# A change to a kernel

A Trainium2 kernel in raw Bass. Each change is traced through the code before it is run; then its result is given, and at the end why.

## The inputs

From the reference program:

~~~python
kernel_name = 'mk_vit_tower_cls_d1_tok_img1024_r4_9b51c9'
~~~

The reference program's inputs, by name, type and shape:

~~~text
x: float32 [16, 64, 256, 4]
cls_tok: float32 [1, 1, 256]
L0_tok_Wq_w: float32 [64, 64]
L0_tok_Wq_b: float32 [64]
L0_tok_Wk_w: float32 [64, 64]
L0_tok_Wk_b: float32 [64]
L0_tok_Wv_w: float32 [64, 64]
L0_tok_Wv_b: float32 [64]
L0_tok_w_bias: float32 [256, 256]
L0_tok_out_w: float32 [256, 256]
L0_tok_out_b: float32 [256]
L0_tok_ln_g: float32 [256]
L0_tok_ln_b: float32 [256]
L0_tok_local_mask: bool [256, 256]
L0_attn_W_in: float32 [256, 256]
L0_attn_b_in: float32 [256]
L0_attn_W_r: float32 [256, 256]
L0_attn_b_r: float32 [256]
L0_attn_W_i: float32 [256, 256]
L0_attn_b_i: float32 [256]
L0_attn_W_out: float32 [256, 256]
L0_attn_b_out: float32 [256]
L0_attn_log_a: float32 [256]
L0_ffn_Wfc_s: float32 [256, 1024]
L0_ffn_bfc_s: float32 [1024]
L0_ffn_Wproj_s: float32 [1024, 256]
L0_ffn_bproj_s: float32 [256]
L0_ffn_Wr: float32 [256, 8]
L0_ffn_Wfc: float32 [8, 256, 1024]
L0_ffn_bfc: float32 [8, 1024]
L0_ffn_Wproj: float32 [8, 1024, 256]
L0_ffn_bproj: float32 [8, 256]
~~~

## The kernel

This version passes the check below. Parts that the changes do not touch are left out, as marked.

~~~python
import concourse.bass as bass
from concourse import mybir
from contextlib import ExitStack
def vit_tower(nc, x, cls_tok, w_proj, bias_t, mask_t, out_w, ln_g, ln_b, w_in, w_r, w_i,
              w_out, b_in, b_r, b_i, b_out, log_a, w_route, fc_w, fc_b, pj_w, pj_b, out):
    F32, F32R, I32, U32, U8 = (mybir.dt.float32, mybir.dt.float32r, mybir.dt.int32,
                               mybir.dt.uint32, mybir.dt.uint8)
    ALU, ACT, AX = mybir.AluOpType, mybir.ActivationFunctionType, mybir.AxisListType
    P = 128
    NIMG, C, LH = x.shape
    H = w_proj.shape[1]
    L = LH // H
    D = C
    M = H * D
    LT, FT = L // P, M // P
    KA = C + 1
    NE = w_route.shape[1]
    HID = fc_w.shape[2]
    HT = HID // P
    BLK = L
    TOK = NIMG * L + 1
    SEQ = L + 1
    CLS_ROW = NIMG * SEQ
    TAIL_ROW = CLS_ROW + 1
    LIST_BLKS = (TOK + BLK - 1) // BLK + 1
    LIST = LIST_BLKS * BLK
    DUMP = NE * LIST
    SBLK = NIMG + 1
    MIN_BLKS = 2
    MAX_BLK = 2 * TOK // BLK + MIN_BLKS * NE
    FIRST_E, GATE_DIFF, GATE2, OUT_ROW = M, M + 1, M + 2, M + 3
    W = M + 4
    EPS = 1e-5
    BIG = 3e38
    v_rows = nc.dram_tensor("v_rows", (DUMP + 2 * P, W), F32, kind="Internal").ap()
    ctx = ExitStack()
    with ctx:
        memory = ctx
        def sb(name, shape, dt=F32):
            return memory.enter_context(nc.sbuf_tensor(name, shape, dt))
        def sem(name):
            return ctx.enter_context(nc.semaphore(name))
        def ps(name, shape):
            return ctx.enter_context(nc.psum_tensor(name, shape, F32))
        ident = sb("ident", [P, P])
        ones_pp = sb("ones_pp", [P, P])
        before = sb("before", [P, P])
# ... lines 48 to 63 left out
        W1H = [sb(f"w1h{i}", [P, FT, HID], F32R) for i in range(2)]
        W1L = [sb(f"w1l{i}", [P, FT, HID], F32R) for i in range(2)]
        W2H = [sb(f"w2h{i}", [P, HT, M], F32R) for i in range(2)]
        W2L = [sb(f"w2l{i}", [P, HT, M], F32R) for i in range(2)]
# ... lines 68 to 70 left out
        G_SLOTS = 4
        g_act = sb("g_act", [P, G_SLOTS, BLK])
        GH = sb("GH", [P, HT, BLK], F32R)
        GL = sb("GL", [P, HT, BLK], F32R)
        XH = [sb(f"xh{i}", [P, FT, BLK], F32R) for i in range(2)]
        XL = [sb(f"xl{i}", [P, FT, BLK], F32R) for i in range(2)]
        yb = sb("yb", [P, 2, M])
        run = sb("run", [P, NE])
# ... lines 79 to 96 left out
        ends_i = sb("ends_i", [P, NE], I32)
# ... lines 98 to 102 left out
        CXH = sb("CXH", [P, FT, 2], F32R)
        CXL = sb("CXL", [P, FT, 2], F32R)
        c_h1 = sb("c_h1", [1, M])
        c_y = sb("c_y", [1, M])
# ... lines 107 to 127 left out
        X = [sb(f"x{i}", [KA, LH]) for i in range(2)]
        E = sb("E", [P, LT, 2 * M])
        tanh_q = sb("tanh_q", [P, LT, M])
        XR = [sb(f"xr{i}", [P, LT, M]) for i in range(2)]
        rden = sb("rden", [P, LT, M])
        Y = sb("Y", [P, LT, M])
        YT = sb("YT", [P, FT, L])
        H0 = [sb(f"h0_{i}", [P, LT, M]) for i in range(2)]
        H1 = [sb(f"h1_{i}", [P, LT, M]) for i in range(2)]
        U = sb("U", [P, LT, M])
        V = [sb(f"v{i}", [P, LT, W]) for i in range(2)]
        UTH = sb("UTH", [P, FT, L], F32R)
        UTL = sb("UTL", [P, FT, L], F32R)
        TR = sb("TR", [P, FT, L])
        TI = sb("TI", [P, FT, L])
        A = sb("A", [P, FT, L])
        S = sb("S", [P, FT, L])
        HS = sb("HS", [P, FT, L])
# ... lines 146 to 165 left out
        CV = sb("CV", [P, W])
# ... lines 167 to 169 left out
        R = sb("R", [P, 2, W])
        info = sb("info", [P, 2, 4])
# ... lines 172 to 179 left out
        ps_t = ps("ps_t", [P, FT, L])
# ... lines 181 to 186 left out
        fc_loop = [ps_proj[:, 0, :], ps_proj[:, 2, :]]
        y_loop = [ps_nd[:, 0, 0:M], ps_nd[:, 1, 0:M]]
# ... lines 189 to 194 left out
        ones_in_x, base_stored = sem("ones_in_x"), sem("base_stored")
# ... lines 196 to 220 left out
        expert_done = sem("expert_done")
        bounds_ready, ends_ready, where_ready = sem("bounds_ready"), sem("ends_ready"), sem("where_ready")
        count_dve, tails_stored = sem("count_dve"), sem("tails_stored")
        rows_loaded, info_read, pt_ready, xh_ready, xl_ready = (
            sem("rows_loaded"), sem("info_read"), sem("pt_ready"), sem("xh_ready"), sem("xl_ready"))
        fc_ready, gelu_done, gh_done, gl_done = (sem("fc_ready"), sem("gelu_done"), sem("gh_done"),
                                                 sem("gl_done"))
        y_ps, y_done, yt_done, sum_done = sem("y_ps"), sem("y_done"), sem("yt_done"), sem("sum_done")
        info_done, added = sem("info_done"), sem("added")
        cls_base, cls_out = sem("cls_base"), sem("cls_out")
        lnb_loaded, lines, route_w = sem("lnb_loaded"), sem("lines"), sem("route_w")
        lg_copied, lg_done, mask_done, dif_done = (sem("lg_copied"), sem("lg_done"),
                                                   sem("mask_done"), sem("dif_done"))
        seconds_stored = sem("seconds_stored")
        run_ready, sel_done = sem("run_ready"), sem("sel_done")
        carried, hx_done = sem("carried"), sem("hx_done")
        cls_row1, cls_s = sem("cls_row1"), sem("cls_s")
        DEPTH = 5
        PEEL = DEPTH + DEPTH % 2
        def steps(step):
            def over(eng):
                for t in range(PEEL):
                    step(t, t % 2)
                with eng.Fori(PEEL // 2, NIMG // 2) as pair:
                    step(pair * 2, 0)
                    step(pair * 2 + 1, 1)
                for t in range(NIMG, NIMG + DEPTH - 1):
                    step(t, t % 2)
            return over
        def live(n):
            return not isinstance(n, int) or 0 <= n < NIMG
        def after(eng, semaphore, value):
            if not isinstance(value, int) or value > 0:
                eng.wait_ge(semaphore, value)
        def at_most(value, limit):
            return min(value, limit) if isinstance(value, int) else value
        CONSTS = 14
        CLS_MASK, CLS_ROUTE, ROUTE = 16, 28, 16
        def dve_wait(dve, semaphore, value, use="dve"):
            dve.wait_ge(semaphore, value)
            if not isinstance(value, int):
                dve.memset(carrier[use][:], 0.0)
        def pool_wait(pool, semaphore, value, use="pool"):
            pool.wait_ge(semaphore, value)
            if not isinstance(value, int):
                half = minus_half[0:1, 0:1]
                return pool.tensor_tensor(carrier[use][:], half, half, ALU.add)
        def flat(buf):
            return buf[:].rearrange("p a b -> p (a b)")
        def over_lt(a):
            return a[:].unsqueeze(1).to_broadcast([P, LT, a.shape[1]])
        def over_e(a):
            return a.unsqueeze(2).to_broadcast([P, LT, NE])
        W_LOADS = 5
        GATE_W = (w_r, w_i, w_in)
        halves = ((0, 0), (1, 0), (0, 1))
        def store_base(sp, n):
            sp.wait_ge(sum_done, n + 1)
            dst = out[bass.ds(n * SEQ + 1, L), :].rearrange("(a p) m -> p a m", p=P)
            sp.dma_start(dst, yb[:]).then_inc(base_stored, 16)
        def mixer_sync(sp):
            def load_x(n, par):
                after(sp, proj_ready, LT * (n - 1))
                sp.dma_start(X[par][0:C, :], x[n]).then_inc(x_loaded[par], 16)
# ... lines 285 to 310 left out
            def step(t, par):
                if live(t) and not (isinstance(t, int) and t < 2):
                    load_x(t, par)
                if live(t - 5):
                    store_base(sp, t - 5)
            return step
        def experts_sync(sp):
            def rows(b):
                return v_rows[bass.ds(b * BLK, BLK), :].rearrange("(p a) m -> p a m", a=2)
            def load_rows(b, source):
                after(sp, pt_ready, b)
                after(sp, info_read, b)
                sp.dma_start(R[:], rows(source)).then_inc(rows_loaded, 16)
            store_base(sp, NIMG - 1)
            sp.wait_ge(ends_ready, 1)
            for e in range(NE):
                end = sp.value_load(ends_i[0:1, e:e + 1], min_val=e * LIST, max_val=e * LIST + TOK)
                sp.dma_start(v_rows[bass.ds(end, BLK), :].rearrange("(p a) m -> p a m", a=2),
                             tail_rows[:]).then_inc(tails_stored, 16)
            sp.wait_ge(tails_stored, 16 * NE)
            sp.wait_ge(cls_scattered, 32)
            for i in range(2):
                sp.wait_ge(scattered[i], 16 * 2 * LT * (NIMG // 2))
            load_rows(0, 0)
            sp.wait_ge(cls_base, 1)
            sp.dma_start(out[CLS_ROW:CLS_ROW + 1, :], c_y[:]).then_inc(base_stored, 16)
            sp.wait_ge(where_ready, 1)
            end = sp.value_load(bounds[0:1, NE:NE + 1], min_val=MIN_BLKS * NE,
                                max_val=MAX_BLK)
            with sp.Fori(1, end) as b:
                source = sp.value_load(where_i[0:1, bass.ds(b, 1)], min_val=0,
                                       max_val=NE * LIST_BLKS - 1)
                load_rows(b, source)
            sp.wait_ge(pt_ready, end)
            sp.wait_ge(info_read, end)
            sp.dma_start(R[:], rows(0)).then_inc(rows_loaded, 16)
            sp.wait_ge(added, end * 32 + 32)
            sp.wait_ge(rows_loaded, end * 16 + 16)
            sp.dma_start(c_y[:], out[CLS_ROW:CLS_ROW + 1, :]).then_inc(cls_out, 16)
            sp.wait_ge(cls_out, 16)
            first_rows = out[0:NIMG * SEQ, :].rearrange("(n s) m -> n s m", s=SEQ)[:, 0, :]
            sp.dma_start(first_rows.rearrange("(a n) m -> a n m", a=1),
                         c_y[:].unsqueeze(1).to_broadcast([1, NIMG, M])).then_inc(cls_out, 16)
            sp.wait_ge(cls_out, 32)
            sp.wait_ge(base_stored, 16 * (NIMG + 1))
        def expert_of(w, g):
            if isinstance(g, int):
                return w[g]
            return w[bass.ds(g, 1)].rearrange("a c n -> (a c) n")
        def fc_of(g):
            return expert_of(fc_w, g).rearrange("(k p) n -> p k n", p=P)
        def pj_of(g):
            return expert_of(pj_w, g).rearrange("(j p) m -> p j m", p=P)
        def load_stage(pool, g):
            if not isinstance(g, int) or g > 0:
                pool_wait(pool, w_split, g, "stage")
            pool.dma_start(stage1[:], fc_of(g)).then_inc(staged, 16)
            pool.dma_start(stage2[:], pj_of(g)).then_inc(staged, 16)
        def load_high(pool, g, i):
            if not isinstance(g, int) or g > 1:
                pool_wait(pool, expert_done, g - 1, "set")
            pool.dma_start(W1H[i][:], fc_of(g)).then_inc(high_loaded, 16)
            pool.dma_start(W2H[i][:], pj_of(g)).then_inc(high_loaded, 16)
            pool.dma_start(fcb[i][:], expert_of(fc_b, g)).then_inc(biases_loaded[i], 16)
            pool.dma_start(pjb[i][:], expert_of(pj_b, g).to_broadcast([P, M])
                           ).then_inc(biases_loaded[i], 16)
        PARTS = 4
        def split_low(pool, g, i, part=None):
            if part in (None, 0):
                pool.wait_ge(staged, g * 32 + 32)
                pool.wait_ge(high_loaded, g * 32 + 32)
            for q in range(PARTS) if part is None else (part,):
                stage, high, low = ((stage1, W1H, W1L), (stage2, W2H, W2L))[q * 2 // PARTS]
                n = 2 * FT * HID // PARTS
                cols = slice((q % (PARTS // 2)) * n, (q % (PARTS // 2) + 1) * n)
                last = pool.tensor_tensor(flat(low[i])[:, cols], flat(stage)[:, cols],
                                          flat(high[i])[:, cols].bitcast(F32), ALU.subtract)
            if part in (None, PARTS - 1):
                last.then_inc(w_split, 1)
        def inv_std(pool, i, n):
            pool.wait_ge(mv_done[i], LT * (n + 1))
            pool.tensor_tensor(ve[i][:], mv[i][:, :, 1], eps[:], ALU.add).then_inc(ve_done[i], 1)
            pool.wait_ge(ve_done[i], n + 1)
            after(pool, [hn_done, u_ready, v_ready][i], LT * n)
            pool.tensor_tensor(rstd[i][:], ve[i][:], minus_half[:], ALU.pow
                               ).then_inc(rstd_done[i], 1)
        def scatter(pool, source, where_to, semaphore):
            pool.indirect_dma_start(out=v_rows, out_offset=bass.IndirectOffsetOnAxis(
                ap=where_to, axis=0), in_=source, in_offset=None).then_inc(semaphore, 16)
        def mixer_pool(pool):
# ... lines 401 to 424 left out
            def cls_inv_std(i, count):
                pool.wait_ge(cls_dve, count)
                pool.tensor_tensor(c_ve[i][:, 0:1], c_mv[i][:, 1:2], eps[0:1, 0:1], ALU.add
                                   ).then_inc(cls_pool, 1)
                pool.wait_ge(cls_pool, 2 * i + 1)
                pool.tensor_tensor(c_rs[i][:, 0:1], c_ve[i][:, 0:1], minus_half[0:1, 0:1], ALU.pow
                                   ).then_inc(cls_pool, 1)
# ... lines 432 to 436 left out
            for i in range(3):
                pool.tensor_tensor(gates_l[i][:], gates_raw[i], gates_h[i][:].bitcast(F32),
                                   ALU.subtract).then_inc(gate_w_split, 1)
            def step(t, par):
                if live(t - 3):
                    inv_std(pool, 2, t - 3)
                if live(t - 1):
# ... lines 444 to 446 left out
                    if isinstance(n, int) and n == 0:
                        pool.wait_ge(w_loaded, 16 * W_LOADS)
                        pool.wait_ge(lnb_loaded, 16)
                    for i, (bc, semaphore, done) in enumerate((
                            (lng_bc, (hn_done, LT * (n + 1)), hg_done),
                            (lnb_bc, (hg_done, n + 1), h0_done))):
# ... lines 453 to 480 left out
        def experts_pool(pool):
            load_stage(pool, 2)
            def add_rows(b):
                pool.wait_ge(carried, b * 2 + 1)
                pool_wait(pool, added, b * 32 + 32).then_inc(carried, 1)
                pool.wait_ge(carried, b * 2 + 2)
                pool_wait(pool, y_done, b * 2 + (2 * SBLK + 2), "y").then_inc(carried, 1)
                for a in range(2):
                    pool.indirect_dma_start(
                        out=out, out_offset=bass.IndirectOffsetOnAxis(ap=rows_to[:, a:a + 1],
                                                                      axis=0),
                        in_=yb[:, a, :], in_offset=None, compute_op=ALU.add).then_inc(added, 16)
            def expert(g, i, first, end, prefetch):
                if prefetch:
                    load_high(pool, g + 1, 1 - i)
                add_rows(first)
                if prefetch:
                    split_low(pool, g + 1, 1 - i)
                if prefetch == 2:
                    load_stage(pool, g + 2)
                with pool.Fori(first + 1, end) as b:
                    add_rows(b)
            def limits(g):
                first = pool.value_load(bounds[0:1, bass.ds(g - 1, 1)], min_val=0,
                                        max_val=MAX_BLK - MIN_BLKS)
                end = pool.value_load(bounds[0:1, bass.ds(g, 1)], min_val=MIN_BLKS,
                                      max_val=MAX_BLK)
                return first, end
            pool.wait_ge(bounds_ready, 1)
            pool.wait_ge(base_stored, 16 * (NIMG + 1))
            pool.tensor_tensor(carrier["start"][:], minus_half[0:1, 0:1], minus_half[0:1, 0:1],
                               ALU.add).then_inc(carried, 1)
            with pool.Fori(0, NE // 2 - 1) as pair:
                for i in (1, 0):
                    g = pair * 2 + (2 - i)
                    expert(g, i, *limits(g), 2)
            expert(NE - 1, 1, *limits(NE - 1), 1)
            expert(NE, 0, *limits(NE), 0)
        def split_product(pe, dst, w, cols, x, width=None):
            parts = [(a, b, k) for a, b in halves for k in range(FT)]
            for q, (a, b, k) in enumerate(parts):
                rhs = x[b][:, k, :] if width is None else x[b][:, k, 0:width]
                last = pe.matmul(dst, w[a][:, k, cols], rhs, start=(q == 0),
                                 stop=(q == len(parts) - 1))
            return last
        def fc(pe, b, i, j, xs, banks):
            if j >= len(banks):
                pe.wait_ge(gelu_done, b * HT + (j - len(banks) + 1))
            split_product(pe, banks[j % len(banks)], (W1H[i], W1L[i]), slice(j * P, (j + 1) * P), xs
                          ).then_inc(fc_ready, 1)
        def project_hidden(pe, b, i, j, banks):
            pe.wait_ge(gl_done, b * HT + (j + 1))
            for a in range(2):
                for q, (g, w) in enumerate(((GH, W2H), (GH, W2L), (GL, W2H))):
                    last = pe.matmul(banks[a], g[:, j, a * P:(a + 1) * P], w[i][:, j, :],
                                     start=(j == 0 and q == 0), stop=(j == HT - 1 and q == 2))
                if j == HT - 1:
                    last.then_inc(y_ps, 1)
        LAG = 3
        def mixer_tensor(pe):
            def columns(row, dst):
                for k in range(FT):
                    for c in range(2):
                        last = pe.matmul(dst[:, 2 * k + c:2 * k + c + 1],
                                         row[0:1, k * P:(k + 1) * P], ones_pp[0:1, 0:1],
                                         start=True, stop=True)
                return last
            def cls_a():
                pe.wait_ge(consts, CONSTS)
                pe.wait_ge(cls_dve, 3)
                columns(c_u, ps_ip[:, 0, :]).then_inc(cls_pe, 1)
                pe.wait_ge(gate_w_split, 6)
                pe.wait_ge(cls_dve, 4)
                for i in range(3):
                    for e in range(FT):
                        dst = ps_ri[:, i // 2, ((i % 2) * FT + e) * 2:((i % 2) * FT + e) * 2 + 2]
                        last = split_product(pe, dst, (gates_h[i], gates_l[i]),
                                             slice(e * P, (e + 1) * P), (c_uh, c_ul))
                last.then_inc(cls_pe, 1)
            def cls_b():
                pe.wait_ge(cls_dve, 7)
                pe.wait_ge(hx_done, 1)
                for k in range(FT):
                    last = pe.matmul(ps_h[0:1, 0, :], c_h[:, k:k + 1], wout_sb[:, k, :],
                                     start=(k == 0), stop=(k == FT - 1))
                last.then_inc(cls_pe, 1)
            def cls_c():
                pe.wait_ge(cls_dve, 10)
                pe.wait_ge(b_done, FT)
                columns(CV, ps_ip[:, 0, :]).then_inc(cls_pe, 1)
                pe.wait_ge(cls_dve, 11)
                pe.wait_ge(prep, 8)
                pe.wait_ge(tanh_done, FT)
                for q, (b, k) in enumerate([(b, k) for b in range(2) for k in range(FT)]):
                    last = pe.matmul(ps_lg[0:2, 0, :], (CXH, CXL)[b][:, k, :], route_hl[:, k, :],
                                     start=(q == 0), stop=(q == 2 * FT - 1))
                last.then_inc(cls_pe, 1)
            def cls_d():
                pe.wait_ge(route_dve, CLS_MASK)
                pe.wait_ge(tanh_done, 2 * FT)
                pe.matmul(ps_tot, ones_r[:], rmask[:, 0, :], start=True, stop=True
                          ).then_inc(cls_pe, 1)
            def head_view(par, lt, h):
                return X[par].rearrange("c (l h) -> c l h", h=H)[:, lt * P:(lt + 1) * P, h]
            def project(n, par, lt):
                pe.wait_ge(x_loaded[par], 8 * (n - par) + 16)
                after(pe, ekv_done, LT * n + lt)
                if lt == 0 and live(n - 5):
                    pe.wait_ge(gelu_done, HT * (n - 4))
                for h in range(H):
                    last = pe.matmul(ps_proj[:, h, :], head_view(par, lt, h), wproj[:, h, :],
                                     start=True, stop=True)
                last.then_inc(proj_ready, 1)
            def transposes(src):
                for lt in range(LT):
                    for f in range(FT):
                        last = pe.transpose(ps_t[:, f, lt * P:(lt + 1) * P],
                                            src[:, lt, f * P:(f + 1) * P], ident[:])
                return last
            def gate_pair(n, e):
                if e == 0:
                    pe.wait_ge(ul_done, n + 1)
                    if live(n - 2):
                        pe.wait_ge(run_ready, n)
                    elif n == 0:
                        pe.wait_ge(cls_dve, 7)
# ... lines 607 to 614 left out
            def input_gate(n, e):
                if e == 0:
                    after(pe, b_done, FT * n)
                    if isinstance(n, int) and n == 1:
                        pe.wait_ge(cls_dve, 11)
                split_product(pe, ps_ip[:, e, :], (gates_h[2], gates_l[2]),
                              slice(e * P, (e + 1) * P), (UTH, UTL)).then_inc(ip_ready, 1)
            def transpose_v(n, t, par):
                pe.wait_ge(v_ready, LT * (n + 1))
                pe.wait_ge(yT_sb, at_most(n + 3, NIMG))
                if isinstance(t, int) and t > NIMG:
                    pe.wait_ge(ul_done, NIMG)
                    pe.wait_ge(vl_done, n)
                transposes(V[1 - par]).then_inc(vT_ps, 1)
            def transpose_u(n):
                pe.wait_ge(u_ready, LT * (n + 1))
                after(pe, vl_done, n - 1)
                transposes(U).then_inc(uT_ps, 1)
            def ranks(n):
                pe.wait_ge(mask_done, n + 1)
                for lt in range(LT):
                    for k in range(lt + 1):
                        pe.matmul(ps_rank[:, lt, :], (before_r if k == lt else ones_r)[:],
                                  rmask[:, k, :], start=(k == 0), stop=(k == lt))
                for k in range(LT):
                    last = pe.matmul(ps_tot, ones_r[:], rmask[:, k, :], start=(k == 0),
                                     stop=(k == LT - 1))
                last.then_inc(rank_ready, 1)
            pe.wait_ge(proj_loaded, 16)
            pe.wait_ge(ones_in_x, 2)
            def step(t, par):
# ... lines 646 to 654 left out
                if live(t - 4):
                    n = t - 4
                    pe.wait_ge(vl_done, n + 1)
                    pe.wait_ge(run_ready, n + 1)
                    pe.wait_ge(tanh_done, at_most(FT * (n + 2), FT * NIMG))
                    for lt in range(LT):
                        for q, (b, k) in enumerate([(b, k) for b in range(2) for k in range(FT)]):
# ... lines 662 to 666 left out
                if live(t - 3):
                    n = t - 3
                    pe.wait_ge(scan_done, FT * (n + 1))
                    pe.wait_ge(hx_done, at_most(n + 2, NIMG))
                    for lt in range(LT):
                        for k in range(FT):
# ... lines 673 to 704 left out
                for j in range(HT + LAG):
                    if j < HT and live(n):
                        if j == 0 and isinstance(n, int) and n == 0:
                            pe.wait_ge(w_split, 1)
                        if j == 0 and not live(t):
                            pe.wait_ge(gelu_done, HT * n)
                        fc(pe, n, 0, j, (XH[par], XL[par]), fc_loop)
                    if j == 1 and live(n):
# ... lines 713 to 732 left out
                        transpose_u(t - 1)
                if isinstance(t, int) and t == 1:
                    cls_b()
                if isinstance(t, int) and t == 2:
                    cls_c()
                if isinstance(t, int) and t == 3:
                    cls_d()
            return step
        def experts_tensor(pe):
            b = NIMG
            for j in range(HT):
                if j >= len(fc_loop):
                    pe.wait_ge(gelu_done, b * HT + (j - len(fc_loop) + 1))
                split_product(pe, fc_loop[j % 2][:, 0:2], (W1H[0], W1L[0]),
                              slice(j * P, (j + 1) * P), (CXH, CXL)).then_inc(fc_ready, 1)
            pe.wait_ge(gl_done, b * HT + HT)
            pe.wait_ge(y_done, 2 * b)
            for j in range(HT):
                for q, (g, w) in enumerate(((GH, W2H), (GH, W2L), (GL, W2H))):
                    last = pe.matmul(y_loop[0][0:2, :], g[:, j, 0:2], w[0][:, j, :],
                                     start=(j == 0 and q == 0), stop=(j == HT - 1 and q == 2))
            last.then_inc(y_ps, 2)
            def transpose_rows(b):
                pe.wait_ge(rows_loaded, b * 16 + 16)
                after(pe, xl_ready, b)
                for a in range(2):
                    for f in range(FT):
                        last = pe.transpose(ps_t[:, f, a * P:(a + 1) * P],
                                            R[:, a, f * P:(f + 1) * P], ident[:])
                last.then_inc(pt_ready, 1)
            def block(b, i, g):
                pe.wait_ge(w_split, g + 1)
                pe.wait_ge(xl_ready, b + 1)
                for j in range(HT):
                    fc(pe, b + SBLK, i, j, (XH[0], XL[0]), fc_after)
                    if j >= LAG:
                        if j == LAG:
                            pe.wait_ge(y_done, b * 2 + 2 * SBLK)
                        project_hidden(pe, b + SBLK, i, j - LAG, y_loop)
                transpose_rows(b + 1)
                for j in range(HT - LAG, HT):
                    project_hidden(pe, b + SBLK, i, j, y_loop)
            pe.wait_ge(vl_done, NIMG)
            transpose_rows(0)
            pe.wait_ge(b_done, FT * NIMG)
            experts(pe, block)
        def experts(eng, block, start=None, finish=None):
            eng.wait_ge(bounds_ready, 1)
            with eng.Fori(0, NE // 2) as pair:
                for i in (1, 0):
                    g = pair * 2 + (2 - i)
                    first = eng.value_load(bounds[0:1, bass.ds(g - 1, 1)], min_val=0,
                                           max_val=MAX_BLK - MIN_BLKS)
                    end = eng.value_load(bounds[0:1, bass.ds(g, 1)], min_val=MIN_BLKS,
                                         max_val=MAX_BLK)
                    if start:
                        start(g, i, pair + (1 - i))
                    with eng.Fori(first, end) as b:
                        block(b, i, g)
                    if finish:
                        finish(g, i)
        def gelu(act, b, i, j, banks, width=BLK):
            act.wait_ge(fc_ready, b * HT + (j + 1))
            if j >= G_SLOTS:
                act.wait_ge(gl_done, b * HT + (j - G_SLOTS + 1))
            act.activation(g_act[:, j % G_SLOTS, 0:width], banks[j % len(banks)][:, 0:width],
                           ACT.Gelu_apprx_tanh, bias=fcb[i][:, j:j + 1]).then_inc(gelu_done, 1)
        def mixer_scalar(act):
            def exp_and_tanh(n, par, lt):
                act.wait_ge(proj_ready, LT * n + lt + 1)
                after(act, nd_ready, LT * n)
                act.activation(E[:, lt, M:2 * M].rearrange("p (h d) -> p h d", h=H),
                               ps_proj[:, :, D:2 * D], ACT.Exp).then_inc(exp_done, 1)
                after(act, t1_done, LT * n)
                act.activation(tanh_q[:, lt, :].rearrange("p (h d) -> p h d", h=H),
                               ps_proj[:, :, 0:D], ACT.Tanh, scale=0.5)
                after(act, hx_done, n - 1)
                act.copy(XR[par][:, lt, :].rearrange("p (h d) -> p h d", h=H),
                         ps_proj[:, :, 3 * D:4 * D]).then_inc(tq_done, 1)
            def cls_a():
                act.wait_ge(cls_pe, 1)
                act.copy(c_uh[:].rearrange("p k c -> p (k c)"), ps_ip[:, 0, 0:2 * FT]
                         ).then_inc(cls_act, 1)
                act.wait_ge(cls_pe, 2)
                act.wait_ge(prep, 3)
                for i in range(2):
                    for e in range(FT):
                        c = (i * FT + e) * 2
                        last = act.activation(c_g[:, i, e:e + 1], ps_ri[:, 0, c:c + 1],
                                              ACT.Tanh, bias=bhalf[:, i, e:e + 1], scale=0.5)
                last.then_inc(cls_act, 1)
            def tanh_route(n):
                act.wait_ge(dif_done, n + 2)
                act.activation(rtanh[:], rdif[:], ACT.Tanh, scale=0.5).then_inc(route_act, 1)
            def high_g(n, j):
                act.wait_ge(gelu_done, n * HT + (j + 1))
                act.copy(GH[:, j, :], g_act[:, j % G_SLOTS, :]).then_inc(gh_done, 1)
            def tanh_gates(n, e):
                act.wait_ge(ri_ready, FT * n + e + 1)
                after(act, s_done, n)
                if isinstance(n, int) and n == 0:
                    act.wait_ge(gate_w_split, 6)
                act.activation(TR[:, e, :], ps_ri[:, 0, :], ACT.Tanh, bias=bhalf[:, 0, e:e + 1],
                               scale=0.5)
                act.activation(TI[:, e, :], ps_ri[:, 1, :], ACT.Tanh, bias=bhalf[:, 1, e:e + 1],
                               scale=0.5).then_inc(tanh_done, 1)
            def step(t, par):
                if live(t):
                    exp_and_tanh(t, par, 0)
                if live(t - 1):
                    act.wait_ge(yT_ps, t)
                    act.copy(YT[:], ps_t[:]).then_inc(yT_sb, 1)
                if isinstance(t, int) and t == 0:
                    act.wait_ge(prep, 2)
# ... lines 847 to 860 left out
                for j in range(HT + 1):
# ... lines 862 to 872 left out
                    if live(t - 3) and j == 6:
                        act.wait_ge(vT_ps, t - 2)
                        after(act, fc_ready, HT * (t - 4))
                        act.copy(XH[1 - par][:], ps_t[:]).then_inc(vh_done, 1)
                    if isinstance(t, int) and t == 1 and j == 6:
                        cls_a()
                    if live(t - 1) and j == 7:
                        act.wait_ge(uT_ps, t)
                        after(act, ip_ready, FT * (t - 1))
                        act.copy(UTH[:], ps_t[:]).then_inc(uh_done, 1)
                if isinstance(t, int) and t == 2:
                    act.wait_ge(cls_pe, 4)
# ... lines 885 to 888 left out
        def experts_scalar(act):
            for j in range(HT):
                gelu(act, NIMG, 0, j, fc_loop, 2)
            def high_x(b):
                act.wait_ge(pt_ready, b + 1)
                act.copy(XH[0][:], ps_t[:]).then_inc(xh_ready, 1)
            def start(g, i, nth):
                act.wait_ge(biases_loaded[i], nth * 32 + 32)
            def block(b, i, g):
                for j in range(HT):
                    gelu(act, b + SBLK, i, j, fc_after)
                high_x(b + 1)
            high_x(0)
            experts(act, block, start)
        def low_g(dve, b, j, width=BLK):
            dve.wait_ge(gh_done, b * HT + (j + 1))
            dve.tensor_tensor(GL[:, j, 0:width], g_act[:, j % G_SLOTS, 0:width],
                              GH[:, j, 0:width].bitcast(F32), ALU.subtract).then_inc(gl_done, 1)
        def mixer_vector(dve):
            def routed(n, instruction, k):
                instruction.then_inc(route_dve, 1)
                dve.wait_ge(route_dve, ROUTE * n + (CLS_ROUTE + k))
            def stats(i, srcs, n):
                for lt, src in enumerate(srcs):
                    dve.bn_stats(st[i][:, lt, :], src).then_inc(raw[i], 1)
                dve_wait(dve, raw[i], LT * (n + 1))
                for lt in range(LT):
                    dve.bn_aggr(mv[i][:, lt, :], st[i][:, lt, :]).then_inc(mv_done[i], 1)
            def norm(i, dst, src, lt):
                return dve.tensor_scalar(dst, src, mv[i][:, lt, 0:1], rstd[i][:, lt:lt + 1],
                                         ALU.subtract, ALU.mult)
# ... lines 920 to 978 left out
            def cls_low():
                dve.wait_ge(cls_act, 1)
                dve.tensor_tensor(c_ul[:].rearrange("p k c -> p (k c)"), ps_ip[:, 0, 0:2 * FT],
                                  c_uh[:].rearrange("p k c -> p (k c)").bitcast(F32), ALU.subtract
                                  ).then_inc(cls_dve, 1)
# ... lines 984 to 999 left out
            def cls_b():
                dve.wait_ge(cls_pe, 3)
                dve.tensor_tensor(c_h1[:], c_row[:], ps_h[0:1, 0, :], ALU.add).then_inc(cls_row1, 1)
                dve.wait_ge(cls_row1, 1)
                dve.tensor_tensor(c_h1[:], c_h1[:], bout_bc[0:1, :], ALU.add).then_inc(cls_row1, 1)
                dve.wait_ge(cls_row1, 2)
                dve.bn_stats(c_st[1][:], c_h1[:]).then_inc(cls_dve, 1)
                dve.wait_ge(cls_dve, 8)
                dve.bn_aggr(c_mv[1][:], c_st[1][:]).then_inc(cls_dve, 1)
                dve.wait_ge(cls_pool, 4)
                dve.tensor_scalar(CV[0:1, 0:M], c_h1[:], c_mv[1][:, 0:1], c_rs[1][:, 0:1],
                                  ALU.subtract, ALU.mult).then_inc(cls_dve, 1)
            def cls_c():
                count = [0]
                def chain(instruction):
                    count[0] += 1
                    instruction.then_inc(route_dve, 1)
                    dve.wait_ge(route_dve, count[0])
# ... lines 1018 to 1049 left out
            def cls_d():
                dve.wait_ge(cls_pe, 6)
                dve.tensor_tensor(run[:], list_f[:], ps_tot, ALU.add).then_inc(run_ready, 1)
            def ekv(n, lt):
                dve.wait_ge(tq_done, LT * n + lt + 1)
                dve.tensor_tensor(E[:, lt, 0:M].rearrange("p (h d) -> p h d", h=H),
                                  ps_proj[:, :, 2 * D:3 * D],
                                  E[:, lt, M:2 * M].rearrange("p (h d) -> p h d", h=H), ALU.mult
                                  ).then_inc(ekv_done, 1)
            def numerator(n, tt):
                dve.wait_ge(nd_ready, LT * n + tt + 1)
                dve.reciprocal(rden[:, tt, :], ps_nd[:, tt, M:2 * M]).then_inc(recip_done, 1)
                if tt == 0:
                    after(dve, yT_ps, n)
                dve.scalar_tensor_tensor(Y[:, tt, :], tanh_q[:, tt, :], 1.0, ps_nd[:, tt, 0:M],
                                         ALU.add, ALU.mult).then_inc(t1_done, 1)
            def shared(n, js):
                if live(n):
                    for j in js:
                        low_g(dve, n, j)
            def step(t, par):
# ... lines 1071 to 1076 left out
                    def chain(instruction):
                        k[0] += 1
                        routed(n, instruction, k[0])
# ... lines 1080 to 1123 left out
                if live(t - 4):
                    n = t - 4
                    v = V[par]
                    dve.wait_ge(route_act, n + 2)
                    chain(dve.tensor_copy(v[:, :, FIRST_E], ridx[:, 0, :]))
                    dve.tensor_scalar(v[:, :, GATE_DIFF], rtanh[:], -1.0, None, ALU.mult)
                    chain(dve.tensor_scalar(v[:, :, GATE2], rtanh[:], 0.5, 0.5, ALU.mult, ALU.add))
                    dve.wait_ge(rank_ready, n + 1)
                    chain(dve.tensor_tensor(rpos[:], ps_rank, over_lt(run), ALU.add))
                    dve.tensor_tensor(run[:], run[:], ps_tot, ALU.add).then_inc(run_ready, 1)
                shared(t - 4, range(0, 1))
                if live(t):
                    numerator(t, 1)
                    dve.wait_ge(t1_done, LT * (t + 1))
                    dve.wait_ge(recip_done, LT * (t + 1))
                    dve.scalar_tensor_tensor(Y[:], Y[:], 0.5, rden[:], ALU.mult, ALU.mult
                                             ).then_inc(y_ready, 1)
                if isinstance(t, int) and t == 1:
                    cls_low()
                shared(t - 4, range(1, 2))
# ... lines 1144 to 1188 left out
                if live(t - 3):
                    n = t - 3
                    dve.wait_ge(vh_done, n + 1)
                    dve.tensor_tensor(XL[1 - par][:], ps_t[:], XH[1 - par][:].bitcast(F32),
                                      ALU.subtract).then_inc(vl_done, 1)
                if live(t - 2):
                    n = t - 2
# ... lines 1196 to 1215 left out
                if live(t - 4):
                    n = t - 4
                    for a in range(2):
                        dve.wait_ge(y_ps, 2 * n + a + 1)
                        if a == 0:
                            after(dve, base_stored, 16 * n)
                        dve.tensor_tensor(yb[:, a, :], y_loop[a], pjb[0][:], ALU.add
                                          ).then_inc(y_done, 1)
                    dve.wait_ge(y_done, 2 * (n + 1))
                    dve.tensor_tensor(yb[:], yb[:], H1[par][:], ALU.add).then_inc(sum_done, 1)
                if isinstance(t, int) and t == 0:
# ... lines 1227 to 1234 left out
                    dve.wait_ge(biases_loaded[0], 32)
            return step
        def experts_vector(dve):
            count = [0]
            def chain(instruction):
                count[0] += 1
                instruction.then_inc(count_dve, 1)
                dve.wait_ge(count_dve, count[0])
            dve.wait_ge(run_ready, NIMG + 1)
            dve.tensor_copy(ends_i[:], run[:]).then_inc(ends_ready, 1)
            chain(dve.tensor_tensor(cnt["size"][:], run[:], list_f[:], ALU.subtract))
            chain(dve.tensor_scalar(cnt_i[:], cnt["size"][:], float(BLK - 1), None, ALU.add))
            chain(dve.tensor_scalar(cnt_s[:], cnt_i[:], BLK.bit_length() - 1, None,
                                    ALU.arith_shift_right))
            chain(dve.tensor_copy(cnt["n"][:], cnt_s[:]))
            chain(dve.tensor_scalar(cnt["blocks"][:], cnt["n"][:], float(MIN_BLKS), None, ALU.max))
            chain(dve.tensor_tensor_scan(cnt["end"][:], ones_pp[:, 0:NE], cnt["blocks"][:],
                                         0.0, ALU.mult, ALU.add))
            dve.memset(bounds[:, 0:1], 0)
            dve.tensor_copy(bounds[:, 1:NE + 1], cnt["end"][:]).then_inc(bounds_ready, 1)
            dve.tensor_scalar(cnt["skip"][:], cnt["blocks"][:], -1.0, float(LIST_BLKS),
                              ALU.mult, ALU.add)
            dve.tensor_copy(hop[:, NE - 1, :], block_f[:])
            chain(dve.memset(carrier["count"][:], 0.0))
            for e in range(NE - 1):
                last = dve.tensor_scalar(hop[:, e, :], block_f[:], cnt["end"][:, e:e + 1],
                                         cnt["skip"][:, e:e + 1], ALU.is_ge, ALU.mult)
            chain(last)
            chain(dve.tensor_reduce(where[:], hop[:].rearrange("p e b -> p b e"), AX.X, ALU.add))
            dve.tensor_copy(where_i[:], where[:]).then_inc(where_ready, 1)
            b = NIMG
            for j in range(HT):
                dve.wait_ge(gelu_done, b * HT + (j + 1))
                dve.tensor_copy(GH[:, j, 0:2], g_act[:, j % G_SLOTS, 0:2]).then_inc(gh_done, 1)
                low_g(dve, b, j, 2)
            dve.wait_ge(y_ps, 2 * b + 2)
            for a in range(2):
                cols = slice(a * P, (a + 1) * P)
                dve.tensor_tensor(c_y[:, cols], y_loop[0][0:1, cols], pjb[0][0:1, cols], ALU.add
                                  ).then_inc(y_done, 1)
            dve.wait_ge(y_done, 2 * b + 2)
            dve.tensor_tensor(c_y[:], c_y[:], c_h1[:], ALU.add).then_inc(cls_base, 1)
            dve.memset(carrier["end"][:], 0.0).then_inc(expert_done, 1)
            dve.wait_ge(base_stored, 16 * NIMG)
            def next_info(b):
                dve.wait_ge(rows_loaded, b * 16 + 16)
                dve.tensor_copy(info[:], R[:, :, M:W]).then_inc(info_read, 1)
            def next_x(b):
                dve.wait_ge(xh_ready, b + 1)
                dve.tensor_tensor(XL[0][:], ps_t[:], XH[0][:].bitcast(F32), ALU.subtract
                                  ).then_inc(xl_ready, 1)
            def start(g, i, nth):
                dve_wait(dve, biases_loaded[i], nth * 32 + 32)
                dve_wait(dve, expert_done, g, "end")
            def block(b, i, g):
                for j in range(HT):
                    dve.wait_ge(gelu_done, (b + SBLK) * HT + (j + 1))
                    dve.tensor_copy(GH[:, j, :], g_act[:, j % G_SLOTS, :]).then_inc(gh_done, 1)
                    if j:
                        low_g(dve, b + SBLK, j - 1)
                    if j == 4:
                        dve.wait_ge(info_read, b + 1)
                        dve.tensor_scalar(info_t[:], info[:, :, 0], number[i][:], None,
                                          ALU.is_equal).then_inc(info_done, 1)
# ... lines 1299 to 1308 left out
                dve.wait_ge(added, b * 32 + 32)
                dve.tensor_copy(rows_to[:], info[:, :, 3]).then_inc(info_done, 1)
                dve.wait_ge(info_done, b * 4 + 4)
                next_info(b + 1)
                for a in range(2):
                    dve.wait_ge(y_ps, b * 2 + (2 * SBLK + a + 1))
                    dve.tensor_tensor(yt[:, a, :], y_loop[a], pjb[i][:], ALU.add
                                      ).then_inc(yt_done, 1)
                dve.wait_ge(yt_done, b * 2 + 2)
                for a in range(2):
                    dve.tensor_scalar(yb[:, a, :], yt[:, a, :], gate[:, a:a + 1], None, ALU.mult
                                      ).then_inc(y_done, 1)
            def finish(g, i):
                dve.tensor_scalar(number[i][:], number[i][:], 2.0, None, ALU.add
                                  ).then_inc(expert_done, 1)
            next_info(0)
            next_x(0)
            experts(dve, block, start, finish)
        block = ctx.enter_context(nc.Block())
        @block.sync
        def _(sp):
            steps(mixer_sync(sp))(sp)
            experts_sync(sp)
        @block.gpsimd
        def _(pool):
            steps(mixer_pool(pool))(pool)
            experts_pool(pool)
        @block.scalar
        def _(act):
            steps(mixer_scalar(act))(act)
            experts_scalar(act)
        @block.vector
        def _(dve):
            steps(mixer_vector(dve))(dve)
            experts_vector(dve)
        @block.tensor
        def _(pe):
            steps(mixer_tensor(pe))(pe)
            experts_tensor(pe)
def kernel(**inputs):
# ... lines 1349 to 1381 left out
    for name, a in list(arrays.items()):
        arrays[name] = a = np.ascontiguousarray(a)
        args.append(nc.dram_tensor(name, a.shape, my.dt.from_np(a.dtype), kind="ExternalInput").ap())
    rows = nimg * (length + 1)
    out = nc.dram_tensor("out", (rows + 1 + 256, m), my.dt.float32, kind="ExternalOutput").ap()
# ... lines 1387 to 1390 left out
~~~

## The check

Each version is built for the chip and then run in the instruction-level simulator with its race detector on. The run must end, and the outputs must be finite and agree with the reference within bounds. A version can fail by a data race, a semaphore race, a deadlock, NaN or inf, wrong values, a read of memory that it has not written, or a refusal by the build. The simulator fills memory that was never written with NaN and refuses most reads of bytes that still belong to an earlier tile.

## Change 1, to the kernel above

~~~diff
--- before.py
+++ after.py
@@ -321,7 +321,6 @@
                 after(sp, pt_ready, b)
                 after(sp, info_read, b)
                 sp.dma_start(R[:], rows(source)).then_inc(rows_loaded, 16)
-            store_base(sp, NIMG - 1)
             sp.wait_ge(ends_ready, 1)
             for e in range(NE):
                 end = sp.value_load(ends_i[0:1, e:e + 1], min_val=e * LIST, max_val=e * LIST + TOK)
@@ -332,6 +331,7 @@
             for i in range(2):
                 sp.wait_ge(scattered[i], 16 * 2 * LT * (NIMG // 2))
             load_rows(0, 0)
+            store_base(sp, NIMG - 1)
             sp.wait_ge(cls_base, 1)
             sp.dma_start(out[CLS_ROW:CLS_ROW + 1, :], c_y[:]).then_inc(base_stored, 16)
             sp.wait_ge(where_ready, 1)
@@ -739,19 +739,6 @@
                     cls_d()
             return step
         def experts_tensor(pe):
-            b = NIMG
-            for j in range(HT):
-                if j >= len(fc_loop):
-                    pe.wait_ge(gelu_done, b * HT + (j - len(fc_loop) + 1))
-                split_product(pe, fc_loop[j % 2][:, 0:2], (W1H[0], W1L[0]),
-                              slice(j * P, (j + 1) * P), (CXH, CXL)).then_inc(fc_ready, 1)
-            pe.wait_ge(gl_done, b * HT + HT)
-            pe.wait_ge(y_done, 2 * b)
-            for j in range(HT):
-                for q, (g, w) in enumerate(((GH, W2H), (GH, W2L), (GL, W2H))):
-                    last = pe.matmul(y_loop[0][0:2, :], g[:, j, 0:2], w[0][:, j, :],
-                                     start=(j == 0 and q == 0), stop=(j == HT - 1 and q == 2))
-            last.then_inc(y_ps, 2)
             def transpose_rows(b):
                 pe.wait_ge(rows_loaded, b * 16 + 16)
                 after(pe, xl_ready, b)
@@ -772,8 +759,21 @@
                 transpose_rows(b + 1)
                 for j in range(HT - LAG, HT):
                     project_hidden(pe, b + SBLK, i, j, y_loop)
+            b = NIMG
+            for j in range(HT):
+                if j >= len(fc_loop):
+                    pe.wait_ge(gelu_done, b * HT + (j - len(fc_loop) + 1))
+                split_product(pe, fc_loop[j % 2][:, 0:2], (W1H[0], W1L[0]),
+                              slice(j * P, (j + 1) * P), (CXH, CXL)).then_inc(fc_ready, 1)
             pe.wait_ge(vl_done, NIMG)
             transpose_rows(0)
+            pe.wait_ge(gl_done, b * HT + HT)
+            pe.wait_ge(y_done, 2 * b)
+            for j in range(HT):
+                for q, (g, w) in enumerate(((GH, W2H), (GH, W2L), (GL, W2H))):
+                    last = pe.matmul(y_loop[0][0:2, :], g[:, j, 0:2], w[0][:, j, :],
+                                     start=(j == 0 and q == 0), stop=(j == HT - 1 and q == 2))
+            last.then_inc(y_ps, 2)
             pe.wait_ge(b_done, FT * NIMG)
             experts(pe, block)
         def experts(eng, block, start=None, finish=None):
@@ -1131,6 +1131,9 @@
                     dve.wait_ge(rank_ready, n + 1)
                     chain(dve.tensor_tensor(rpos[:], ps_rank, over_lt(run), ALU.add))
                     dve.tensor_tensor(run[:], run[:], ps_tot, ALU.add).then_inc(run_ready, 1)
+                    if isinstance(n, int) and n == NIMG - 1:
+                        dve.wait_ge(run_ready, NIMG + 1)
+                        dve.tensor_copy(ends_i[:], run[:]).then_inc(ends_ready, 1)
                 shared(t - 4, range(0, 1))
                 if live(t):
                     numerator(t, 1)
@@ -1241,7 +1244,6 @@
                 instruction.then_inc(count_dve, 1)
                 dve.wait_ge(count_dve, count[0])
             dve.wait_ge(run_ready, NIMG + 1)
-            dve.tensor_copy(ends_i[:], run[:]).then_inc(ends_ready, 1)
             chain(dve.tensor_tensor(cnt["size"][:], run[:], list_f[:], ALU.subtract))
             chain(dve.tensor_scalar(cnt_i[:], cnt["size"][:], float(BLK - 1), None, ALU.add))
             chain(dve.tensor_scalar(cnt_s[:], cnt_i[:], BLK.bit_length() - 1, None,
@@ -1262,11 +1264,20 @@
             chain(last)
             chain(dve.tensor_reduce(where[:], hop[:].rearrange("p e b -> p b e"), AX.X, ALU.add))
             dve.tensor_copy(where_i[:], where[:]).then_inc(where_ready, 1)
+            def next_info(b):
+                dve.wait_ge(rows_loaded, b * 16 + 16)
+                dve.tensor_copy(info[:], R[:, :, M:W]).then_inc(info_read, 1)
+            def next_x(b):
+                dve.wait_ge(xh_ready, b + 1)
+                dve.tensor_tensor(XL[0][:], ps_t[:], XH[0][:].bitcast(F32), ALU.subtract
+                                  ).then_inc(xl_ready, 1)
             b = NIMG
             for j in range(HT):
                 dve.wait_ge(gelu_done, b * HT + (j + 1))
                 dve.tensor_copy(GH[:, j, 0:2], g_act[:, j % G_SLOTS, 0:2]).then_inc(gh_done, 1)
                 low_g(dve, b, j, 2)
+            next_info(0)
+            next_x(0)
             dve.wait_ge(y_ps, 2 * b + 2)
             for a in range(2):
                 cols = slice(a * P, (a + 1) * P)
@@ -1276,13 +1287,6 @@
             dve.tensor_tensor(c_y[:], c_y[:], c_h1[:], ALU.add).then_inc(cls_base, 1)
             dve.memset(carrier["end"][:], 0.0).then_inc(expert_done, 1)
             dve.wait_ge(base_stored, 16 * NIMG)
-            def next_info(b):
-                dve.wait_ge(rows_loaded, b * 16 + 16)
-                dve.tensor_copy(info[:], R[:, :, M:W]).then_inc(info_read, 1)
-            def next_x(b):
-                dve.wait_ge(xh_ready, b + 1)
-                dve.tensor_tensor(XL[0][:], ps_t[:], XH[0][:].bitcast(F32), ALU.subtract
-                                  ).then_inc(xl_ready, 1)
             def start(g, i, nth):
                 dve_wait(dve, biases_loaded[i], nth * 32 + 32)
                 dve_wait(dve, expert_done, g, "end")
@@ -1321,8 +1325,6 @@
             def finish(g, i):
                 dve.tensor_scalar(number[i][:], number[i][:], 2.0, None, ALU.add
                                   ).then_inc(expert_done, 1)
-            next_info(0)
-            next_x(0)
             experts(dve, block, start, finish)
         block = ctx.enter_context(nc.Block())
         @block.sync
~~~

### Trace

1. The hunks in order.
 - SP: `store_base(sp, NIMG - 1)` moves from before the `ends_ready` wait to after `load_rows(0, 0)`. It touches `yb`, `out`, `sum_done`, `base_stored`.
 - PE: the class-token `fc` loop stays first. `vl_done` wait and `transpose_rows(0)` now precede the class-token projection. They touch `ps_t`, `R`, `pt_ready`, `y_loop[0]`, `y_ps`.
 - DVE mixer: at n == NIMG-1, a wait on `run_ready` and the copy to `ends_i` with `ends_ready`. The copy leaves `experts_vector`.
 - DVE experts: `next_info(0)` and `next_x(0)` move between the class-token GH/GL loop and the `y_ps` wait. They touch `info`, `XL[0]`, `info_read`, `xl_ready`.

2. Does the new `run_ready` wait hang? `cls_d` gives 1, and image n gives one more: after n=0 the value is 2, after n=5 it is 7, after NIMG-1 it is NIMG+1. The last increment stands directly before the wait, on the same engine. The branch runs at t = NIMG+3, the last trip of `range(NIMG, NIMG + DEPTH - 1)`, where t is an int. The copy runs once and reads the final `run`; `wait_ge(run_ready, NIMG + 1)` also orders this same-engine read after write.

3. Early `ends_ready` lets SP store tails while the last image's scatters may still run. Do the bytes meet? A tail covers `end` to `end+BLK-1` of list e; routed rows lie below `end`. LIST has `(TOK + BLK - 1) // BLK + 1` blocks, so a tail from at most e*LIST+TOK stays inside its list. The dump rows start at NE*LIST. The old code also issued tails before its `scattered[i]` waits, so no printed edge ordered them then; disjoint addresses are what carry both versions. The position arithmetic is partly left out, but untouched.

4. Is row block 0 complete when loaded? `tails_stored` 16*NE, `cls_scattered` 32 and both `scattered` waits still stand before `load_rows(0, 0)`. All writers of `v_rows` are covered.

5. Does the delayed base store starve anyone? DVE's mixer waits at most `base_stored` 16*(NIMG-1), met by stores 0 to NIMG-2; the last of these is issued at t = NIMG+3. `experts_vector` waits 16*NIMG only after incrementing `cls_base`. SP needs `sum_done` NIMG, from the mixer, then `cls_base`. Pool's wait for 16*(NIMG+1) follows. No cycle appears.

6. Could the class-token store's increments meet DVE's `base_stored` 16*NIMG wait? SP issues `store_base`, waits `cls_base`, then issues the `c_y` store on the same semaphore. The Trainium skill's DMA page warns that completion is not FIFO per issuing engine and that shared semaphores can mix counts. Formerly the pair was also issued without a `base_stored` wait between, but `tails_stored` and `rows_loaded` activity lay between them. A checker that credits a later wait on the queue would have seen the old store finished; one that orders completions within the queue sees both versions as sound. This stays a real residual risk, since the protected bytes are `yb`, rewritten in block 0. Before that rewrite DVE also waits `y_ps` and `added`, neither of which covers the base store.

7. Circular wait among PE, ACT and DVE? PE finishes the class-token fc using `gelu_done`; ACT's gelus at j >= 4 use `gl_done`; DVE's loop supplies it. Then PE waits `rows_loaded` 16, which depends on mixer work and SP only. PE gives `pt_ready` 1; ACT, past its gelus, runs `high_x(0)`; DVE runs `next_x(0)`. PE meanwhile projects, giving `y_ps` 2*NIMG+2, which DVE waits for afterwards. The chain ends.

8. Is `ps_t` free at the earlier transpose? `wait_ge(vl_done, NIMG)` moved along, so DVE's last read is over, and ACT's `vh_done` copy precedes that. The projection writes `ps_nd`, separate from `ps_t`. `XH[0]` and `XL[0]` were last read by fc of NIMG-2, as NIMG-1 uses parity 1; PE passed that before `pt_ready`.

9. `xl_ready` 1 now comes earlier. What relied on it? Block 0's first gelus reuse `g_act` slots without a `gl_done` wait at j < 4. DVE issues all class-token `low_g` before `next_x(0)`, and `gl_done` b*HT+HT waited by PE before projection closes it, since block 0's fc follows in PE order. GH is rewritten only after `gelu_done` of block 0, after PE's in-order projection; DVE also waited `y_ps`. `y_loop[0]` is protected by `y_done` 2*SBLK, which includes the class token's two increments. `fc_after` is left out.

10. `info` and R: `load_rows(1)` waits `pt_ready` 1 and `info_read` 1. `info` is next overwritten by `next_info(1)` after `info_done`. W set 0 is reloaded after `expert_done` 1, still behind `y_ps`. Counts and names hold.

11. No certain fault emerges. The riskiest access is the rewrite of `yb` behind `dve.wait_ge(base_stored, 16 * NIMG)`, with the store and class-token store now close together; a semaphore race is the likeliest failure. The early tails rest on disjoint rows. The forecast is a pass.

Verdict before the run: it passes the check (chance of passing: 77 in 100).

### Result

The version failed with a semaphore race.

~~~text
SemaphoreRace: SP (I-274) increments semaphore 112:base_stored from 256 to 272 and is not ordered after DVE (I-3429)'s wait for it >= 256, which can be met by SP (I-272) (incremented it to 256) and also by this update: on hardware the wait may pass after either.
~~~

## Trying a fix

Step 6 names this pair: SP's `store_base` (I-272, to 256) and `c_y` store (I-274, to 272), against DVE's wait for 256, both after `cls_base`. The second increment must follow the counted ones; an SP wait for `16 * NIMG` before that store supplies this.

~~~diff
--- before.py
+++ after.py
@@ -334,4 +334,5 @@
             store_base(sp, NIMG - 1)
             sp.wait_ge(cls_base, 1)
+            sp.wait_ge(base_stored, 16 * NIMG)
             sp.dma_start(out[CLS_ROW:CLS_ROW + 1, :], c_y[:]).then_inc(base_stored, 16)
             sp.wait_ge(where_ready, 1)
~~~

SP now issues the class-token store only once `base_stored` holds the 256 that DVE counts, so its increment to 272 is ordered after those increments. The new wait depends only on stores already issued, so it adds no cycle; Pool's total of 272 is unchanged. The remaining risk is a fault that the first one hid in block 0, where `fc_after` and some lines are left out; the printed counts hold. Chance of passing: 88 in 100.

The patched version passed the check.

The run confirms that the added SP wait cures the race; the patched version was not run on a chip. It gives up the overlap of the last base store with the class-token store and keeps every move of the change. "must follow the counted ones" is too strict: following DVE's wait is also safe, so that wait could instead precede the `cls_base` increment. "both after `cls_base`" does not fit `store_base`, issued before SP's wait for it.

## Why change 1 failed

An increment that a wait does not count is safe when it is ordered after that wait or after the increments that the wait counts. The message states the failing case, and the Trainium skill's DMA page warns of two DMAs in flight on one semaphore. Before the change, SP waited for `tails_stored` between the two stores; the tails came after the base store, which likely ordered its increment first.

On a chip the wait could pass early, but `yb` looks safe. `next_info(1)` waits for `rows_loaded` 32 before block 0 rewrites `yb`. That 128-partition load follows both stores, and the page says an increment lands after every earlier write of its SDMA engine. Not run.

The trace in hindsight. Step 6 found the pair and then let it go as "a real residual risk", and step 11 forecast a pass. It left open which kind of checker runs, and the forecast of a pass fits only the one that orders completions within the queue and "sees both versions as sound". The result shows that the checker is not of that kind. For the other kind, the printed code shows what changed: the old order had `sp.wait_ge(tails_stored, 16 * NE)` between the stores, and the new order has only `sp.wait_ge(cls_base, 1)`.

Step 6's statement that DVE waits for `y_ps` and `added`, "neither of which covers the base store", before the rewrite of `yb` omits `next_info(b + 1)`, whose wait in block 0 is for `rows_loaded` 32. Block 0's `y_ps` also comes after that load, because PE runs `transpose_rows(b + 1)` before the last projections. The counts in steps 2, 5 and 7 hold.

To carry over. When a DMA is moved past a wait on its own queue, check whether that wait was what completed it before the next DMA on the same semaphore; if the later increment is then ordered neither after a wait that does not count it nor after the increments that this wait counts, this is a semaphore race even when the data bytes are guarded elsewhere.
